# A change to a kernel

A Trainium2 kernel in Tile for eight cores. Each change is traced through the code before it is run; then its result is given, and at the end why.

## The inputs

From the reference program:

~~~python
kernel_name = 'mk_decoder_postln_d1_seqx_r8_bb1ab0'
~~~

The reference program's inputs, by name, type and shape, before any split over the cores:

~~~text
x: bfloat16 [128, 64, 128]
ctx_1024: bfloat16 [128, 64, 128]
L0_attn_norm_scale: bfloat16 [128]
L0_attn_in_w: bfloat16 [128, 512]
L0_attn_in_b: bfloat16 [512]
L0_attn_conv_w: bfloat16 [4, 256]
L0_attn_conv_b: bfloat16 [256]
L0_attn_xproj_w: bfloat16 [256, 96]
L0_attn_dt_w: bfloat16 [64, 256]
L0_attn_dt_b: bfloat16 [256]
L0_attn_A_log: bfloat16 [256, 16]
L0_attn_D: bfloat16 [256]
L0_attn_out_w: bfloat16 [256, 128]
L0_attn_out_b: bfloat16 [128]
L0_xattn_Wq: bfloat16 [128, 128]
L0_xattn_bq: bfloat16 [128]
L0_xattn_Wk: bfloat16 [128, 128]
L0_xattn_bk: bfloat16 [128]
L0_xattn_Wv: bfloat16 [128, 128]
L0_xattn_bv: bfloat16 [128]
L0_xattn_Wo: bfloat16 [128, 128]
L0_xattn_bo: bfloat16 [128]
L0_ffn_w_router: bfloat16 [8, 128]
L0_ffn_wg: bfloat16 [8, 128, 176]
L0_ffn_wu: bfloat16 [8, 128, 176]
L0_ffn_wd: bfloat16 [8, 176, 128]
L0_ffn_wg_s: bfloat16 [128, 176]
L0_ffn_wu_s: bfloat16 [128, 176]
L0_ffn_wd_s: bfloat16 [176, 128]
~~~

## The kernel

This version passes the check below.

~~~python
import ml_dtypes
import numpy as np
import concourse.bass as bass
from concourse import mybir
BF = mybir.dt.bfloat16
F16 = mybir.dt.float16
F32 = mybir.dt.float32
ACT = mybir.ActivationFunctionType
OP = mybir.AluOpType
AX = mybir.AxisListType
T = 64
P = "L0_attn_"
X = "L0_xattn_"
M = "L0_ffn_"
def input_shard_spec():
    ax = ("core_a", "core_b", "hbm")
    return {"x": (ax, None, None), "ctx_1024": (ax, None, None)}
def _consts():
    p = np.arange(128)
    parts = {}
    parts["ident"] = np.eye(128)
    parts["maskb"] = -(p[:, None] % 8 == np.arange(8)[None]).astype(np.float32)
    parts["id64"] = (p[:, None] % 64 == np.arange(64)[None]).astype(np.float32)
    parts["nblk"] = -(p[:, None] // 64 == p[None] // 64).astype(np.float32)
    parts["maskc"] = (p[:, None] // 16 == np.arange(8)[None]).astype(np.float32)
    s0 = np.zeros((128, 128))
    s0[0] = 1
    parts["sel0"] = s0
    ind = np.zeros((128, T, 8))
    for k in range(4):
        ind[k, max(0, 3 - k):] = 1
    ind[32] = 1
    parts["ind"] = ind.reshape(128, -1)
    se = np.zeros((128, 8, 128))
    for e in range(8):
        se[e, e] = 1
    parts["sele"] = se.reshape(128, -1)
    out = []
    for names in (("ident", "maskc", "sel0", "ind", "sele"), ("ident", "maskb", "id64", "nblk")):
        off, cols, o = {}, [], 0
        for k in names:
            off[k] = (o, parts[k].shape[1])
            o += parts[k].shape[1]
            cols.append(parts[k])
        out.append((np.concatenate(cols, 1), off))
    return out
def kernel(tc, ins, outs):
    nc = tc.nc
    out = outs[0]
    V, S, G, PE = nc.vector, nc.scalar, nc.gpsimd, nc.tensor
    x_d, ctx_d = ins["x"], ins["ctx_1024"]
    (arr, off), (arrb, offb) = _consts()
    table = nc.inline_tensor(arr.astype(np.float16))
    tableb = nc.inline_tensor(arrb.astype(ml_dtypes.bfloat16))
    TN = "h (p j) d -> p h j d"
    with tc.sbuf_pool(name="w", bufs=1) as wp, tc.sbuf_pool(name="a", bufs=1) as ap_, \
            tc.psum_pool(name="ps", bufs=1) as pp, \
            tc.tile_pool(name="dr", bufs=1, space=bass.MemoryType.DRAM) as dp, \
            nc.allow_non_contiguous_dma(reason="small per-partition vectors"):
        def W(shape, dt, name):
            return wp.tile(shape, dt, name=name, tag=name)
        def PS(shape=(128, 512), dt=F32, tag="ar"):
            return pp.tile(list(shape), dt, name="ps_" + tag, tag=tag, bufs=1 if tag[0] == "y" else 2)
        def BIG(shape, dt, name):
            return ap_.tile(shape, dt, name=name, tag=name[:3], bufs=3)
        def T2(shape, dt, name):
            return ap_.tile(shape, dt, name=name, tag="t2k", bufs=5)
        def SM(shape, name, bufs=2):
            return ap_.tile(shape, F32, name=name, tag=name, bufs=bufs)
        dma = nc.sync.dma_start
        dma2 = nc.scalar.dma_start
        cst = W([128, arr.shape[1]], F16, "cst")
        cstb = W([128, arrb.shape[1]], BF, "cstb")
        def C(name):
            o, n = off[name]
            return cst[:, o:o + n]
        def CB(name):
            o, n = offb[name]
            return cstb[:, o:o + n]
        def flat(t):
            return t.rearrange("p a c -> p (a c)")
        xt = W([128, 2, 4, 128], BF, "xt")
        dma(out=xt[:], in_=x_d[:, :, :].rearrange("(h b) t d -> h (b t) d", h=2).rearrange(TN, j=4))
        c1 = off["ident"][1] + off["maskc"][1]
        c2 = c1 + off["sel0"][1] + off["ind"][1]
        dma2(out=cst[:, 0:c1], in_=table[:, 0:c1])
        in_w = W([128, 512], BF, "in_w")
        dma(out=in_w[:], in_=ins[P + "in_w"][:, :])
        nsc = W([128, 1], BF, "nsc")
        dma(out=nsc[:], in_=ins[P + "norm_scale"][:].rearrange("(p o) -> p o", o=1))
        cwb = T2([128, 4, 256], BF, "cwb")
        dma(out=cwb[:], in_=ins[P + "conv_w"][:, :].rearrange("k i -> (k i)").partition_broadcast(128).rearrange("p (k i) -> p k i", k=4))
        cw4 = W([4, 256], BF, "cw4")
        G.dma_start(out=cw4[:], in_=ins[P + "conv_w"][:, :])
        ib4 = W([4, 256], BF, "ib4")
        G.dma_start(out=ib4[:], in_=ins[P + "in_b"][0:256].partition_broadcast(4))
        bias_r = W([1, 512], BF, "bias_r")
        G.dma_start(out=bias_r[0:1, 0:256], in_=ins[P + "conv_b"][:].rearrange("(o i) -> o i", o=1))
        G.dma_start(out=bias_r[0:1, 256:512], in_=ins[P + "in_b"][256:512].rearrange("(o i) -> o i", o=1))
        dma(out=cst[:, c1:c2], in_=table[:, c1:c2])
        dma(out=cstb[:], in_=tableb[:, :])
        al = W([128, 256], BF, "al")
        dma(out=al[:], in_=ins[P + "A_log"][:, :].rearrange("(l g) n -> l (g n)", l=16).unsqueeze(1).to_broadcast([16, 8, 256]))
        xw = W([128, 2, 96], BF, "xw")
        dma(out=xw[:], in_=ins[P + "xproj_w"][:, :].rearrange("(p k) c -> p k c", k=2))
        dtw = W([97, 256], BF, "dtw")
        V.memset(dtw[64:96], 0.0)
        dma(out=dtw[0:64], in_=ins[P + "dt_w"][:, :])
        dma(out=dtw[96:97], in_=ins[P + "dt_b"][:].rearrange("(o i) -> o i", o=1))
        Dv = W([128, 2], BF, "Dv")
        dma(out=Dv[:], in_=ins[P + "D"][:].rearrange("(p k) -> p k", k=2))
        ow = W([128, 2, 128], BF, "ow")
        dma(out=ow[:], in_=ins[P + "out_w"][:, :].rearrange("(p k) c -> p k c", k=2))
        brow = W([128, 3, 4, 128], BF, "brow")
        G.memset(brow[:], 0.0)
        for k, nme in enumerate((P + "out_b", X + "bo", X + "bv")):
            dma(out=brow[0:1, k], in_=ins[nme][:].partition_broadcast(4).rearrange("(o a) c -> o a c", o=1))
        wr4 = W([128, 4, 128], BF, "wr4")
        for k, nme in enumerate(("Wq", "Wk", "Wv", "Wo")):
            dma(out=wr4[:, k], in_=ins[X + nme][:, :])
        bqk = W([128, 2], BF, "bqk")
        for k, nme in enumerate(("bq", "bk")):
            dma(out=bqk[:, k:k + 1], in_=ins[X + nme][:].rearrange("(p o) -> p o", o=1))
        ct = W([128, 2, 4, 128], BF, "ct")
        dma(out=ct[:], in_=ctx_d[:, :, :].rearrange("(h b) t d -> h (b t) d", h=2).rearrange(TN, j=4))
        dma(out=cst[:, c2:], in_=table[:, c2:])
        wrt = W([8, 128], BF, "wrt")
        dma(out=wrt[:], in_=ins[M + "w_router"][:, :])
        biasw = W([128, 512], F16, "biasw")
        Dz = [[W([128, 8, 16, 64], F16, f"Dz{h}{w}") for w in range(2)] for h in range(2)]
        Kz = [t[0] for t in Dz]
        def late(h, o, n):
            return Dz[h][1][:].rearrange("p a b c -> p (a b c)")[:, o:o + n].bitcast(BF)
        mo = [0]
        def moe_w(n):
            o = mo[0]
            mo[0] += n * 128
            return late(0, o, n * 128).rearrange("p (a c) -> p a c", c=128)
        mh = W([128, 8], F32, "mh")
        V.memset(mh[:], -0.5)
        def rstd(dst, var, eps):
            n = var.shape[-1]
            tmp = SM([128, n], "rs_t%d" % n)
            V.tensor_scalar(tmp[:], var, eps, None, OP.add)
            G.tensor_tensor(dst, tmp[:], mh[:, :n], OP.pow)
        st = [dict(), dict()]
        G.memzero(biasw[:].bitcast(mybir.dt.uint32))
        for w in range(2):
            for h in range(2):
                G.memzero(Dz[h][w][:].rearrange("p a b c -> p (a b c)").bitcast(mybir.dt.uint32))
        def rms(h):
            sq = T2([128, 4, 128], F32, "sq")
            for j in range(4):
                V.scalar_tensor_tensor(out=sq[:, j], in0=xt[:, h, j], scalar=1.0 / 128, in1=xt[:, h, j],
                                       op0=OP.mult, op1=OP.mult, accum_out=ss[:, h * 4 + j:h * 4 + j + 1])
        pwu = PS(tag="s1")
        for k in range(9):
            PE.matmul(pwu[:], xt[:, 0, 0], flat(xt[:, 0]), start=True, stop=True)
        ss = W([128, 8], F32, "ss")
        rms(0)
        rms(1)
        rs = W([128, 8], F32, "rs")
        V.tensor_scalar(ss[:], ss[:], 1e-6, None, OP.add)
        S.sqrt(rs[:], ss[:])
        V.reciprocal(rs[:], rs[:])
        nscf = W([128, 1], F32, "nscf")
        V.tensor_copy(nscf[:], nsc[:])
        w1 = T2([128, 512], F32, "w1")
        V.tensor_scalar(w1[:], in_w[:], nscf[:, 0:1], None, OP.mult)
        wc = W([128, 4, 256], F16, "wc")
        for k in range(4):
            V.tensor_tensor(wc[:, k], w1[:, 0:256], cwb[:, k], OP.mult)
        wgt = W([128, 256], F16, "wgt")
        V.tensor_copy(wgt[:], w1[:, 256:512])
        V.tensor_tensor(biasw[0:4, 0:256], cw4[:], ib4[:], OP.mult)
        V.tensor_copy(biasw[32:33, :], bias_r[:])
        def pre1(h):
            d = st[h]
            xn = ap_.tile([128, 4, 128], F16, name="xn", tag="tA", bufs=2)
            pt = PS((128, 512), F16, f"y{h}")
            for j in range(4):
                V.tensor_scalar(xn[:, j], xt[:, h, j], rs[:, h * 4 + j:h * 4 + j + 1], None, OP.mult)
                PE.transpose(pt[:, j * 128:(j + 1) * 128], xn[:, j], C("ident"))
            xnT = W([128, 24 + 512], F16, f"xnT{h}")
            V.memset(xnT[:, 0:24], 0.0)
            S.copy(xnT[:, 24:].rearrange("p (tq j b) -> p j b tq", j=4, b=8), pt[:].rearrange("p (j b tq) -> p j b tq", j=4, b=8))
            conv = W([128, 2, 512], F16, f"conv{h}")
            gate = W([128, 2, 512], F16, f"gate{h}")
            for k in range(2):
                pc = PS(tag="ar")
                for q in range(4):
                    PE.matmul(pc[:], wc[:, q, k::2], xnT[:, 8 * q:8 * q + 512], start=(q == 0), stop=False)
                PE.matmul(pc[:], biasw[:, k:256:2], C("ind"), start=False, stop=True)
                S.activation(conv[:, k], pc[:], ACT.Silu)
            d.update(conv=conv, gate=gate, xnT=xnT)
        def pre1g(h):
            d = st[h]
            for k in range(2):
                pg = PS(tag="ar")
                PE.matmul(pg[:], wgt[:, k::2], d["xnT"][:, 24:], start=True, stop=False)
                PE.matmul(pg[:], biasw[:, 256 + k::2], C("ind"), start=False, stop=True)
                S.activation(d["gate"][:, k], pg[:], ACT.Silu)
        def pre2(h):
            d = st[h]
            conv = d["conv"]
            px = PS((96, 512), tag=f"s{h}")
            for k in range(2):
                PE.matmul(px[:], xw[:, k], conv[:, k], start=(k == 0), stop=(k == 1))
            xp = W([97, 512], F16, f"xp{h}")
            V.memset(xp[96:97], 1.0)
            S.copy(xp[0:96], px[:])
            dT = T2([128, 2, 512], F16, "dT")
            scr = d["scr"] = dp.tile([128, 16, 2, 32], F16, name=f"scr{h}", tag=f"scr{h}")
            for k in range(2):
                pd = PS(tag=f"s{h}")
                PE.matmul(pd[:], dtw[:, k::2], xp[:].rearrange("p (w t b) -> p w b t", w=2, b=8), start=True, stop=True)
                S.activation(dT[:, k], pd[:], ACT.Softplus)
                dma(out=scr[:, :, k, :], in_=dT[:, k].rearrange("p (b t) -> p b t", t=32))
            d["dT"] = dT
        def load_dz(h, w):
            src = st[h]["scr"][:, w * 8:(w + 1) * 8].rearrange("(l a) b c t -> l b a (c t)", l=16)
            for l in range(16):
                (dma if w or l % 8 in (0, 1, 3, 5, 6) else G.dma_start)(out=Dz[h][w][l * 8:l * 8 + 8, :, l, :], in_=src[l])
        def pre3a(h):
            d = st[h]
            conv = d["conv"]
            pb = PS((128, 4, 32), tag=f"y{h}")
            for j in range(4):
                for k in range(2):
                    PE.matmul(pb[:, j], conv[:, k, j * 128:(j + 1) * 128], xw[:, k, 64:96], start=(j == 0 and k == 0),
                              stop=(j == 3 and k == 1), skip_group_check=True)
            bc = W([128, 4, 32], F16, f"bc{h}")
            V.tensor_copy(bc[:], pb[:])
            pc = PS(tag="ar")
            for k in range(2):
                PE.matmul(pc[:], xwc[:, k].rearrange("p b n -> p (b n)"), conv[:, k], start=(k == 0), stop=(k == 1))
            Cz = W([128, 64, 8], F16, f"Cz{h}")
            V.tensor_tensor(Cz[:], pc[:].rearrange("p (t b) -> p t b", b=8),
                            C("maskc").unsqueeze(1).to_broadcast([128, 64, 8]), OP.mult)
            d.update(Cz=Cz, bc=bc, Bz=[])
        def pre3(h):
            d = st[h]
            conv = d["conv"]
            uT = T2([128, 2, 512], F16, "uT")
            for k in range(2):
                V.tensor_tensor(uT[:, k].rearrange("p (w t b) -> p w t b", w=2, b=8), conv[:, k].rearrange("p (w t b) -> p w t b", w=2, b=8),
                                d["dT"][:, k].rearrange("p (w b t) -> p w t b", w=2, b=8), OP.mult)
            u = W([128, 4, 256], F16, f"u{h}")
            pu = PS((128, 1024), F16, f"y{h}")
            for j in range(4):
                for k in range(2):
                    PE.transpose(pu[:, j * 256 + k * 128: j * 256 + (k + 1) * 128], uT[:, k, j * 128:(j + 1) * 128], C("ident"))
            S.copy(u[:].rearrange("p j i -> p (j i)"), pu[:])
            d.update(u=u)
        def bz(h, j):
            d = st[h]
            t = ap_.tile([128, 128, 16], F16, name="Bz", tag="Bz", bufs=4)
            d["Bz"].append(t)
            for q in range(2):
                (V if j == 0 else G).tensor_tensor(
                    t[:, q * 64:(q + 1) * 64], C("ident")[:, q * 64:(q + 1) * 64].unsqueeze(2).to_broadcast([128, 64, 16]),
                    d["bc"][:, j, 0:16].unsqueeze(1).to_broadcast([128, 64, 16]), OP.mult)
        def mkucb(h):
            d = st[h]
            cbm = SM([128, 4, 16], "cbm")
            V.tensor_tensor(cbm[:], d["bc"][:, :, 0:16], d["bc"][:, :, 16:32], OP.mult)
            cb = SM([128, 4], "cb")
            V.tensor_reduce(cb[:], cbm[:], AX.X, OP.add)
            ucb = W([128, 4, 256], F16, f"ucb{h}")
            for j in range(4):
                V.tensor_scalar(ucb[:, j], d["u"][:, j], cb[:, j:j + 1], None, OP.mult)
            d["ucb"] = ucb
            d["ssm"] = W([128, 2, 512], F16, f"ssm{h}")
        CH = [(8 * c, 8) for c in range(8)]
        def dA_at(h, t):
            for c, (t0, n) in enumerate(CH):
                if t < t0 + n:
                    return st[h]["dA"][c][:, t - t0]
        def argexp(h, c):
            d = st[h]
            t0, n = CH[c]
            dA = BIG([128, 8, 256], F16, f"dA{h}_{c}")
            d.setdefault("dA", []).append(dA)
            for g2 in range(4):
                k, a0 = g2 // 2, g2 % 2 * 4
                tt = k * 32 + t0 % 32
                pa = PS(tag="ar")
                for q in range(4):
                    a = a0 + q
                    PE.matmul(pa[:, q * 128:(q + 1) * 128], Az[:, a * 2 + k].rearrange("p b n -> p (b n)"),
                              Dz[h][t0 // 32][:, a, :, tt:tt + n], start=(q == 0), stop=(q == 3), skip_group_check=True)
                S.activation(dA[:].rearrange("p t (k l a) -> p k a l t", k=2, l=16)[:, k, a0:a0 + 4],
                             pa[:].rearrange("p (a l t) -> p a l t", a=4, l=16), ACT.Exp)
                yield
        def rec_dbx(h, t):
            d = st[h]
            s = PS((128, 256), F32, f"s{h}")
            j, tl = t // 16, t % 16
            PE.matmul(s[:], d["Bz"][j][:, tl * 8:tl * 8 + 8, :].rearrange("p b n -> p (b n)"), d["u"][:, j], start=True, stop=(t == 0))
            d["s", t] = s
        def rec_step(h, t):
            d = st[h]
            if t < T - 1:
                if t == 0:
                    rec_dbx(h, 0)
                s = d.pop(("s", t))
                if t > 0:
                    PE.matmul(s[:], C("ident"), dA_at(h, t), start=False, stop=True)
                if t + 1 < T - 1:
                    rec_dbx(h, t + 1)
                sl = dA_at(h, t + 1)
                V.tensor_tensor(sl, s[:], sl, OP.mult)
            c, tl = t // 16, t % 16
            if tl == 0:
                py = d["py"] = PS((128, 2, 128), tag=f"y{h}")
                for k in range(2):
                    PE.matmul(py[:, k], dD[:, k], d["conv"][:, k, c * 128:(c + 1) * 128], start=(k == 0), stop=False, skip_group_check=True)
            py = d["py"]
            if tl == 8:
                for k in range(2):
                    PE.matmul(py[:, k], d["ucb"][:, c, k * 128:(k + 1) * 128], C("ident"), start=False, stop=False, skip_group_check=True)
            if t > 0:
                for k in range(2):
                    PE.matmul(py[:, k, tl * 8:tl * 8 + 8], dA_at(h, t)[:, k * 128:(k + 1) * 128], d["Cz"][:, t],
                              start=False, stop=(tl == 15 and k == 1), skip_group_check=True)
            if tl == 15:
                V.tensor_tensor(d["ssm"][:].rearrange("p k (b t) -> p k t b", b=8)[:, :, c * 16:(c + 1) * 16],
                                py[:].rearrange("p k (t b) -> p k t b", b=8),
                                d["gate"][:, :, c * 128:(c + 1) * 128].rearrange("p k (t b) -> p k t b", b=8), OP.mult)
        wT = W([128, 4, 128], BF, "wT")
        Vb = W([128, 8, 16, 2, 9], F16, "Vb")
        kT = T2([128, 16, 64], F16, "kT")
        def kv():
            pw = PS((128, 512), BF, "ar")
            for k in range(4):
                PE.transpose(pw[:, k * 128:(k + 1) * 128], wr4[:, k], CB("ident"))
            S.copy(wT[:].rearrange("p a c -> p (a c)"), pw[:])
            yield
            for h in range(2):
                pt = PS((128, 512), BF, "ar")
                for j in range(4):
                    PE.transpose(pt[:, j * 128:(j + 1) * 128], ct[:, h, j], CB("ident"))
                ctT = ap_.tile([128, 512], BF, name="ctT", tag="tA", bufs=2)
                S.copy(ctT[:].rearrange("p (q j) -> p j q", j=4), pt[:].rearrange("p (j q) -> p j q", j=4))
                yield
                pk = PS(tag="ar")
                PE.matmul(pk[:], wT[:, 1], ctT[:], start=True, stop=True)
                S.activation(kT[:, h * 8:(h + 1) * 8].rearrange("p b k -> p (b k)"), pk[:], ACT.Identity, bias=bqkf[:, 1:2])
                yield
                pv = PS((128, 4, 128), tag="ar")
                PE.matmul(pv[:].rearrange("p a c -> p (a c)"), C("sel0"), brow[:, 2].rearrange("p a c -> p (a c)"), start=True, stop=False, skip_group_check=True)
                for j in range(4):
                    PE.matmul(pv[:, j], ctT[:, j * 128:(j + 1) * 128], wT[:, 2], start=False, stop=(j == 3), skip_group_check=True)
                for b2 in range(2):
                    sl = slice(b2 * 64, (b2 + 1) * 64)
                    S.copy(Vb[sl, h * 4:(h + 1) * 4, :, b2, 0:8], pv[sl].rearrange("p j (a e) -> p j a e", e=8))
                yield
        def layernorm(ps, dst):
            stt = SM([128, 4, 6], "stt")
            mv = SM([128, 4, 2], "mv")
            for j in range(4):
                V.bn_stats(stt[:, j], ps[:, j])
                V.bn_aggr(mv[:, j], stt[:, j])
            rs = SM([128, 4], "lrs")
            rstd(rs[:], mv[:, :, 1], 1e-5)
            for j in range(4):
                V.tensor_scalar(dst[:, j], ps[:, j], mv[:, j, 0:1], rs[:, j:j + 1], OP.subtract, OP.mult)
        def transpose4(src, name, tag):
            pt = PS((128, 512), F16, tag)
            for j in range(4):
                PE.transpose(pt[:, j * 128:(j + 1) * 128], src[:, j], C("ident"))
            o = ap_.tile([128, 512], F16, name=name, tag={"x1T": "tA"}.get(name, name), bufs=2)
            S.copy(o[:].rearrange("p (q j) -> p j q", j=4), pt[:].rearrange("p (j q) -> p j q", j=4))
            return o
        def attn(h):
            d = st[h]
            Y, SS = f"y{h}", f"s{h}"
            pr = PS((128, 4, 128), tag=Y)
            PE.matmul(flat(pr[:]), C("ident"), flat(xt[:, h]), start=True, stop=False, skip_group_check=True)
            PE.matmul(flat(pr[:]), C("sel0"), flat(brow[:, 0]), start=False, stop=False, skip_group_check=True)
            for j in range(4):
                for k in range(2):
                    PE.matmul(pr[:, j], d["ssm"][:, k, j::4], ow[:, k], start=False,
                              stop=(j == 3 and k == 1), skip_group_check=True)
            x1 = ap_.tile([128, 4, 128], F16, name="x1", tag="x1", bufs=2)
            layernorm(pr, x1)
            x1T = transpose4(x1, "x1T", Y)
            pq = PS(tag=Y)
            PE.matmul(pq[:], wT[:, 0], x1T[:], start=True, stop=True)
            qT = ap_.tile([128, 512], F16, name="qT", tag="qT", bufs=2)
            V.tensor_scalar(qT[:], pq[:], bqkf[:, 0:1], 1.0 / np.sqrt(8.0), OP.add, OP.mult)
            at = T2([64, 8, 16, 8], F16, "at")
            for j in range(4):
                mx = ap_.tile([128, 16], BF, name="mx", tag=f"mx{h}", bufs=2)
                po = PS((64, 16, 2, 9), tag=Y)
                for q in range(2):
                    ps_ = PS((128, 8, 64), tag=SS)
                    for b2 in range(2):
                        b = j * 2 + b2
                        PE.matmul(flat(ps_[b2 * 64:(b2 + 1) * 64]), qT[:, b * 64:(b + 1) * 64],
                                  flat(Kz[h][:, b, q * 8:(q + 1) * 8]), start=True, stop=True)
                    mq = mx[:, q * 8:(q + 1) * 8]
                    V.tensor_reduce(mq, ps_[:], AX.X, OP.max)
                    md = ap_.tile([128, 8, 64], BF, name="md", tag=f"md{h}", bufs=2)
                    G.tensor_tensor(md[:], CB("id64").unsqueeze(1).to_broadcast([128, 8, 64]),
                                    mq.unsqueeze(2).to_broadcast([128, 8, 64]), OP.mult)
                    ps_ = PS((128, 8, 64), tag=SS)
                    for a in range(8):
                        for b2 in range(2):
                            b = j * 2 + b2
                            PE.matmul(ps_[b2 * 64:(b2 + 1) * 64, a], Kz[h][:, b, q * 8 + a], qT[:, b * 64:(b + 1) * 64],
                                      start=(a == 0), stop=False, skip_group_check=True)
                    PE.matmul(flat(ps_[:]), CB("nblk"), flat(md[:]), start=False, stop=True, skip_group_check=True)
                    pT = ap_.tile([128, 8, 64], F16, name="pT", tag=f"pT{h}", bufs=2)
                    S.activation(flat(pT[:]), flat(ps_[:]), ACT.Exp)
                    for a in range(8):
                        PE.matmul(po[:, q * 8 + a], pT[:, a], Vb[:, h * 4 + j, q * 8 + a], start=(q + a == 0),
                                  stop=(q == 1 and a == 7), skip_group_check=True)
                    d["pT"] = pT
                rc = ap_.tile([64, 16, 2], F32, name="rc", tag=f"rc{h}", bufs=2)
                V.reciprocal(rc[:], po[:, :, :, 8])
                for b2 in range(2):
                    V.tensor_tensor(at[:, j * 2 + b2], po[:, :, b2, 0:8], rc[:, :, b2].unsqueeze(2).to_broadcast([64, 16, 8]), OP.mult)
                yield
            pt = PS((128, 512), F16, Y)
            for b in range(8):
                PE.transpose(pt[:, b * 64:(b + 1) * 64], at[:, b].rearrange("p a e -> p (a e)"), C("ident")[0:64, 0:64])
            aT = ap_.tile([128, 512], F16, name="aT", tag="tA", bufs=2)
            S.copy(aT[:], pt[:])
            p2 = PS((128, 4, 128), tag=Y)
            PE.matmul(flat(p2[:]), C("ident"), flat(x1[:]), start=True, stop=False, skip_group_check=True)
            PE.matmul(flat(p2[:]), C("sel0"), flat(brow[:, 1]), start=False, stop=False, skip_group_check=True)
            for j in range(4):
                PE.matmul(p2[:, j], aT[:, j::4], wT[:, 3], start=False, stop=(j == 3), skip_group_check=True)
            x2 = ap_.tile([128, 4, 128], F16, name="x2", tag="x2", bufs=2)
            layernorm(p2, x2)
            d["x2"] = x2
            yield
        wrT = W([128, 8], BF, "wrT")
        wgA = moe_w(9)
        wuA = moe_w(9)
        wgB = moe_w(5)
        wuB = moe_w(10)
        wdA = moe_w(9)
        wdB = moe_w(5)
        cwz = [W([128, 512], F16, f"cwz{h}") for h in range(2)]
        def moe(h):
            d = st[h]
            x2 = d["x2"]
            x2T = transpose4(x2, "x2T", f"s{h}")
            pl = PS((128, 4, 8), tag=f"s{h}")
            for j in range(4):
                PE.matmul(pl[:, j], x2T[:, j * 128:(j + 1) * 128], wrT[:], start=(j == 0), stop=(j == 3), skip_group_check=True)
            lg = SM([128, 4, 8], "lg")
            V.tensor_copy(lg[:], pl[:])
            m8 = SM([128, 4, 8], "m8")
            for j in range(4):
                V.max(m8[:, j], lg[:, j])
            ex = SM([128, 4, 8], "ex")
            V.tensor_tensor(ex[:], lg[:], m8[:, :, 0:1].to_broadcast([128, 4, 8]), OP.subtract)
            S.activation(flat(ex[:]), flat(ex[:]), ACT.Exp)
            z = SM([128, 4], "z")
            V.tensor_reduce(z[:], ex[:], AX.X, OP.add)
            V.reciprocal(z[:], z[:])
            msk = SM([128, 4, 8], "msk")
            V.tensor_tensor(msk[:], lg[:], m8[:, :, 1:2].to_broadcast([128, 4, 8]), OP.is_ge)
            V.tensor_tensor(ex[:], ex[:], z[:].unsqueeze(2).to_broadcast([128, 4, 8]), OP.mult)
            V.tensor_tensor(ex[:], ex[:], msk[:], OP.mult)
            z2 = SM([128, 4], "z2")
            V.tensor_reduce(z2[:], ex[:], AX.X, OP.add)
            V.tensor_scalar(z2[:], z2[:], 1e-20, None, OP.add)
            V.reciprocal(z2[:], z2[:])
            cw = ap_.tile([128, 4, 8], F16, name="cw", tag="cw", bufs=2)
            V.tensor_tensor(cw[:], ex[:], z2[:].unsqueeze(2).to_broadcast([128, 4, 8]), OP.mult)
            pt = PS((8, 512), F16, f"s{h}")
            for j in range(4):
                PE.transpose(pt[:, j * 128:(j + 1) * 128], cw[:, j], C("ident"))
            V.tensor_copy(cwz[h][0:8, :], pt[:])
            yield
            xeb = [ap_.tile([128, 4, 512], F16, name="xe", tag="Bz", bufs=4) for _ in range(2)]
            xe = [xeb[e // 4][:, e % 4] for e in range(8)] + [x2T[:]]
            py = PS((128, 4, 128), tag=f"y{h}")
            for j in range(4):
                PE.matmul(py[:, j], x2T[:, j::4], C("ident"), start=(j == 0), stop=False, skip_group_check=True)
            blocks = [(wgA[:, 8], [(wuA[:, 8], 8)], wdA[:, 8]), (wgB[:, 4], [(wuB[:, 8], 8)], wdB[:, 4])]
            for e in range(8):
                blocks.append((wgA[:, e], [(wuA[:, e], e)], wdA[:, e]))
                if e % 2 == 1:
                    k = e // 2
                    blocks.append((wgB[:, k], [(wuB[:, e - 1], e - 1), (wuB[:, e], e)], wdB[:, k]))
            def mkxe(e):
                pb = PS(tag="ar")
                PE.matmul(pb[:], C("sele")[:, e * 128:(e + 1) * 128], cwz[h][:], start=True, stop=True)
                if e % 2 == 0:
                    V.tensor_tensor(xe[e], x2T[:], pb[:], OP.mult)
                else:
                    cb_ = ap_.tile([128, 512], F16, name="cbs", tag="cbs", bufs=2)
                    S.copy(cb_[:], pb[:])
                    V.tensor_tensor(xe[e], x2T[:], cb_[:], OP.mult)
            nx = 0
            for i, (wg, us, wd) in enumerate(blocks):
                pg = PS(tag=f"s{h}")
                PE.matmul(pg[:], wg, x2T[:], start=True, stop=True)
                sg = ap_.tile([128, 512], F16, name="sg", tag="sg", bufs=3)
                if i < 3:
                    S.copy(sg[:, 0:1], st[1]["pT"][:, 7, 63:64])
                S.activation(sg[:], pg[:], ACT.Silu)
                pu = PS(tag="ar")
                for q, (wu, e) in enumerate(us):
                    PE.matmul(pu[:], wu, xe[e], start=(q == 0), stop=(q == len(us) - 1))
                if nx < 8:
                    mkxe(nx)
                    nx += 1
                hd = ap_.tile([128, 512], F16, name="hd", tag="hd", bufs=3)
                V.tensor_tensor(hd[:], pu[:], sg[:], OP.mult)
                for j in range(4):
                    PE.matmul(py[:, j], hd[:, j::4], wd, start=False,
                              stop=(i == len(blocks) - 1 and j == 3), skip_group_check=True)
                yield
            o = W([128, 4, 128], BF, f"o{h}")
            layernorm(py, o)
            every = late(1, h * 4096, 4096).rearrange("p (r f) -> p r f", r=8)
            with tc.collective(replica_groups=[list(range(8))], shared_outs=[every], sems=1) as cc:
                (recv,) = cc.sems
                cc.remote_dma_broadcast_einops(every, flat(o[:]), remote_sem=recv, repeat="R p f -> S p R f")
                cc.wait_inc(recv, 16, acquire=[every])
            dst = out[:, :, :].rearrange("(r h b) t c -> h r (b t) c", r=8, h=2)[h].rearrange("r (p j) c -> p r (j c)", j=4)
            for r in range(0, 8, 2):
                (dma if r % 4 else dma2)(out=dst[:, r:r + 2], in_=every[:, r:r + 2])
            yield
        def run(*gens):
            gens = list(gens)
            while gens:
                for g in list(gens):
                    if next(g, "end") == "end":
                        gens.remove(g)
        alc = W([128, 256], F32, "alc")
        V.tensor_scalar(alc[:], al[:], 85.0, None, OP.min)
        ae = W([128, 16, 16], F32, "ae")
        S.activation(ae[:].rearrange("p g n -> p (g n)"), alc[:], ACT.Exp)
        Az = W([128, 16, 8, 16], BF, "Az")
        for q in range(2):
            G.tensor_tensor(Az[:, q::2], ae[:, q::2].unsqueeze(2).to_broadcast([128, 8, 8, 16]),
                                          CB("maskb").unsqueeze(1).unsqueeze(3).to_broadcast([128, 8, 8, 16]), OP.mult)
        for h in range(2):
            pre1(h)
        xwc = W([128, 2, 8, 16], BF, "xwc")
        V.tensor_copy(xwc[:], xw[:, :, 80:96].unsqueeze(2).to_broadcast([128, 2, 8, 16]))
        for h in range(2):
            pre2(h)
        for w in range(2):
            for h in range(2):
                load_dz(h, w)
        for h in range(2):
            pre3a(h)
        bz(0, 0)
        pre3(0)
        bz(1, 0)
        pre3(1)
        dD = W([128, 2, 128], BF, "dD")
        Dvf = W([128, 2], F32, "Dvf")
        V.tensor_copy(Dvf[:], Dv[:])
        for k in range(2):
            V.tensor_scalar(dD[:, k], CB("ident"), Dvf[:, k:k + 1], None, OP.mult)
        for h in range(2):
            mkucb(h)
        for t in cwz:
            G.memzero(t[:].bitcast(mybir.dt.uint32))
        G.memset(Vb[:], 0.0)
        for b2 in range(2):
            G.memset(Vb[b2 * 64:(b2 + 1) * 64, :, :, b2, 8:9], 1.0)
        bqkf = W([128, 2], F32, "bqkf")
        G.tensor_copy(bqkf[:], bqk[:])
        def moe_weights():
            for t in (wgB, wuB, wdB):
                G.memzero(flat(t[:]).bitcast(mybir.dt.uint32))
            for (dst, dstB, nme) in ((wgA, wgB, "wg"), (wuA, wuB, "wu")):
                src = ins[M + nme][:, :, :].rearrange("e h i -> h e i")
                ss = ins[M + nme + "_s"][:, :]
                dma(out=dst[:, 0:8], in_=src[:, :, 0:128])
                dma(out=dst[:, 8], in_=ss[:, 0:128])
                for par in range(2):
                    if nme == "wg":
                        dma(out=dstB[:, 0:4, par * 64:par * 64 + 48], in_=src[:, par::2, 128:176])
                    else:
                        dma(out=dstB[:, par:8:2, par * 64:par * 64 + 48], in_=src[:, par::2, 128:176])
                dma(out=dstB[:, (4 if nme == "wg" else 8), 0:48], in_=ss[:, 128:176])
            sd = ins[M + "wd"][:, :, :].rearrange("e i h -> i e h")
            sds = ins[M + "wd_s"][:, :]
            dma(out=wdA[:, 0:8], in_=sd[0:128])
            dma(out=wdA[:, 8], in_=sds[0:128])
            for par in range(2):
                dma(out=wdB[par * 64:par * 64 + 48, 0:4], in_=sd[128:176, par::2])
            dma(out=wdB[0:48, 4], in_=sds[128:176])
        def load_kz(h):
            for a in range(16):
                (dma if a % 2 else G.dma_start)(out=Kz[h][a * 8:a * 8 + 8, :, a, :], in_=kT[a * 8:a * 8 + 8, h * 8:(h + 1) * 8])
        def bg(h):
            for c in range(1, len(CH)):
                if c == 2:
                    S.copy(st[h]["gate"][:, :, 0:1], st[h]["dA"][1][:, 0, 0:2].unsqueeze(2))
                    pre1g(h)
                yield from argexp(h, c)
                if c == 4:
                    if h == 0:
                        yield from kv()
                        pt = PS((128, 8), BF, "ar")
                        PE.transpose(pt[:], wrt[:], CB("ident")[0:8, 0:8])
                        S.copy(wrT[:], pt[:])
                    load_kz(h)
        run(argexp(0, 0))
        run(argexp(1, 0))
        LAG = 16
        work = [bg(0), bg(1)]
        for p in range(T + LAG):
            for h in range(2):
                t = p - h * LAG
                if 0 <= t < T:
                    if t % 16 == 0 and t + 16 < T:
                        bz(h, t // 16 + 1)
                    rec_step(h, t)
                    next(work[h], None)
        for w in work:
            for _ in w:
                pass
        moe_weights()
        run(attn(0))
        run(attn(1))
        run(moe(0), moe(1))
~~~

## The check

Each version is built for the chip and then run in the instruction-level simulator with its race detector on. The run must end, and the outputs must be finite and agree with the reference within bounds. A version can fail by a data race, a semaphore race, a deadlock, NaN or inf, wrong values, a read of memory that it has not written, or a refusal by the build. The simulator fills memory that was never written with NaN and refuses most reads of bytes that still belong to an earlier tile. Tile gives a tile its slot at its first write; tiles of one tag take their slots in the order in which the code first writes them, while other ready work may be reordered; a deadlock over slots is found when the kernel is built.

## Change 1, to the kernel above

~~~diff
--- before.py
+++ after.py
@@ -363,8 +363,13 @@
                 V.bn_aggr(mv[:, j], stt[:, j])
             rs = SM([128, 4], "lrs")
             rstd(rs[:], mv[:, :, 1], 1e-5)
-            for j in range(4):
-                V.tensor_scalar(dst[:, j], ps[:, j], mv[:, j, 0:1], rs[:, j:j + 1], OP.subtract, OP.mult)
+            nb = SM([128, 4], "lnb")
+            V.scalar_tensor_tensor(out=nb[:], in0=mv[:, :, 0], scalar=-1.0, in1=rs[:], op0=OP.mult, op1=OP.mult)
+            for j in range(4):
+                if j % 2:
+                    V.tensor_scalar(dst[:, j], ps[:, j], mv[:, j, 0:1], rs[:, j:j + 1], OP.subtract, OP.mult)
+                else:
+                    S.activation(dst[:, j], ps[:, j], ACT.Identity, bias=nb[:, j:j + 1], scale=rs[:, j:j + 1])
         def transpose4(src, name, tag):
             pt = PS((128, 512), F16, tag)
             for j in range(4):
@@ -384,43 +389,55 @@
                               stop=(j == 3 and k == 1), skip_group_check=True)
             x1 = ap_.tile([128, 4, 128], F16, name="x1", tag="x1", bufs=2)
             layernorm(pr, x1)
+            yield
             x1T = transpose4(x1, "x1T", Y)
             pq = PS(tag=Y)
             PE.matmul(pq[:], wT[:, 0], x1T[:], start=True, stop=True)
             qT = ap_.tile([128, 512], F16, name="qT", tag="qT", bufs=2)
             V.tensor_scalar(qT[:], pq[:], bqkf[:, 0:1], 1.0 / np.sqrt(8.0), OP.add, OP.mult)
             at = T2([64, 8, 16, 8], F16, "at")
-            for j in range(4):
-                mx = ap_.tile([128, 16], BF, name="mx", tag=f"mx{h}", bufs=2)
-                po = PS((64, 16, 2, 9), tag=Y)
-                for q in range(2):
-                    ps_ = PS((128, 8, 64), tag=SS)
+            yield
+            def scores(u):
+                j, q = u // 2, u % 2
+                ps_ = PS((128, 8, 64), tag=SS)
+                for b2 in range(2):
+                    b = j * 2 + b2
+                    PE.matmul(flat(ps_[b2 * 64:(b2 + 1) * 64]), qT[:, b * 64:(b + 1) * 64],
+                              flat(Kz[h][:, b, q * 8:(q + 1) * 8]), start=True, stop=True)
+                mx = ap_.tile([128, 8], BF, name="mx", tag=f"mx{h}", bufs=2)
+                V.tensor_reduce(mx[:], ps_[:], AX.X, OP.max)
+                md = ap_.tile([128, 8, 64], BF, name="md", tag=f"md{h}", bufs=2)
+                G.tensor_tensor(md[:], CB("id64").unsqueeze(1).to_broadcast([128, 8, 64]),
+                                mx[:].unsqueeze(2).to_broadcast([128, 8, 64]), OP.mult)
+                return md
+            md = scores(0)
+            yield
+            po = None
+            for u in range(8):
+                j, q = u // 2, u % 2
+                nxt = scores(u + 1) if u < 7 else None
+                ps_ = PS((128, 8, 64), tag=SS)
+                for a in range(8):
                     for b2 in range(2):
                         b = j * 2 + b2
-                        PE.matmul(flat(ps_[b2 * 64:(b2 + 1) * 64]), qT[:, b * 64:(b + 1) * 64],
-                                  flat(Kz[h][:, b, q * 8:(q + 1) * 8]), start=True, stop=True)
-                    mq = mx[:, q * 8:(q + 1) * 8]
-                    V.tensor_reduce(mq, ps_[:], AX.X, OP.max)
-                    md = ap_.tile([128, 8, 64], BF, name="md", tag=f"md{h}", bufs=2)
-                    G.tensor_tensor(md[:], CB("id64").unsqueeze(1).to_broadcast([128, 8, 64]),
-                                    mq.unsqueeze(2).to_broadcast([128, 8, 64]), OP.mult)
-                    ps_ = PS((128, 8, 64), tag=SS)
-                    for a in range(8):
-                        for b2 in range(2):
-                            b = j * 2 + b2
-                            PE.matmul(ps_[b2 * 64:(b2 + 1) * 64, a], Kz[h][:, b, q * 8 + a], qT[:, b * 64:(b + 1) * 64],
-                                      start=(a == 0), stop=False, skip_group_check=True)
-                    PE.matmul(flat(ps_[:]), CB("nblk"), flat(md[:]), start=False, stop=True, skip_group_check=True)
-                    pT = ap_.tile([128, 8, 64], F16, name="pT", tag=f"pT{h}", bufs=2)
-                    S.activation(flat(pT[:]), flat(ps_[:]), ACT.Exp)
-                    for a in range(8):
-                        PE.matmul(po[:, q * 8 + a], pT[:, a], Vb[:, h * 4 + j, q * 8 + a], start=(q + a == 0),
-                                  stop=(q == 1 and a == 7), skip_group_check=True)
-                    d["pT"] = pT
-                rc = ap_.tile([64, 16, 2], F32, name="rc", tag=f"rc{h}", bufs=2)
-                V.reciprocal(rc[:], po[:, :, :, 8])
-                for b2 in range(2):
-                    V.tensor_tensor(at[:, j * 2 + b2], po[:, :, b2, 0:8], rc[:, :, b2].unsqueeze(2).to_broadcast([64, 16, 8]), OP.mult)
+                        PE.matmul(ps_[b2 * 64:(b2 + 1) * 64, a], Kz[h][:, b, q * 8 + a], qT[:, b * 64:(b + 1) * 64],
+                                  start=(a == 0), stop=False, skip_group_check=True)
+                PE.matmul(flat(ps_[:]), CB("nblk"), flat(md[:]), start=False, stop=True, skip_group_check=True)
+                pT = ap_.tile([128, 8, 64], F16, name="pT", tag=f"pT{h}", bufs=2)
+                S.activation(flat(pT[:]), flat(ps_[:]), ACT.Exp)
+                yield
+                if q == 0:
+                    po = PS((64, 16, 2, 9), tag=Y)
+                for a in range(8):
+                    PE.matmul(po[:, q * 8 + a], pT[:, a], Vb[:, h * 4 + j, q * 8 + a], start=(q + a == 0),
+                              stop=(q == 1 and a == 7), skip_group_check=True)
+                d["pT"] = pT
+                md = nxt
+                if q == 1:
+                    rc = ap_.tile([64, 16, 2], F32, name="rc", tag=f"rc{h}", bufs=2)
+                    V.reciprocal(rc[:], po[:, :, :, 8])
+                    for b2 in range(2):
+                        V.tensor_tensor(at[:, j * 2 + b2], po[:, :, b2, 0:8], rc[:, :, b2].unsqueeze(2).to_broadcast([64, 16, 8]), OP.mult)
                 yield
             pt = PS((128, 512), F16, Y)
             for b in range(8):
@@ -610,7 +627,7 @@
                     load_kz(h)
         run(argexp(0, 0))
         run(argexp(1, 0))
-        LAG = 16
+        LAG = 4
         work = [bg(0), bg(1)]
         for p in range(T + LAG):
             for h in range(2):
@@ -624,6 +641,5 @@
             for _ in w:
                 pass
         moe_weights()
-        run(attn(0))
-        run(attn(1))
+        run(attn(0), attn(1))
         run(moe(0), moe(1))
~~~

### Trace

1. The diff, hunk by hunk.
 - `layernorm`: a new tile `nb` (tag `lnb`, [128,4] F32, bufs 2). Columns j=0,2 go to `S.activation(... ACT.Identity, bias, scale)`, and j=1,3 stay on V.
 - `attn`: extra yields. `scores(u)` writes `ps_` (tag s{h}), `mx` (now [128,8]) and `md`. The loop over u=0..7 computes scores one unit ahead, and `po` (tag y{h}) is first written at q==0.
 - `LAG = 16` becomes `LAG = 4`, which changes the relative order of `rec_step`, `bz`, `bg(0)` and `bg(1)`. Tags involved are Bz, ar, dA0, dA1, tA and t2k, with buffers `kT`, `Vb` and `Kz`.
 - `run(attn(0)); run(attn(1))` becomes `run(attn(0), attn(1))`, sharing tags tA, x1, x2, qT, t2k, stt, mv, lrs, rs_t4 and lnb.

2. `layernorm`. `nb` = -mean*rs, and Identity computes rs*ps + nb = (ps-mean)*rs, the same value as the V form. `mv` and `rs` are written before `nb`, and `nb` before the activations. Bias and scale are [128,1] F32 SBUF operands. ACT reads PSUM and writes F16 or BF to SBUF, which is legal: the 4-byte rule concerns writes into PSUM. V and ACT alternate on one bank, and two engines there at once would be a collision by the Trainium skill's PSUM page; Tile's same-bank tracking between engines puts them in series. The growth is 64 bytes per partition. This closes.

3. Does the look-ahead in `attn` fill tag s{h} or `md` beyond two slots? The write order on s{h} is S0, S1, E0, S2, E1, and so on to S7, E6, E7. S1 takes the second slot, and E0 needs S0 released, which `V.tensor_reduce(mx[:], ps_[:]...)` does. S2 needs S1 released by its own reduce. E1 needs E0 released by the Exp. For `md`: md0 and md1 are live at E0; md2 is written after E0's `CB("nblk")` matmul in code order. At u=7 `nxt` is None. `mx` frees once `md` is made. No cycle results.

4. Tag y{h}, one slot: pr, pt, pq, po(j=0..3), pt, p2. po for j=1 is first written at u=2, after u=1 emitted the reciprocal and both `at` multiplies. Each predecessor's last reader precedes its successor. With both halves running, y0/y1 and s0/s1 are separate. Shared tags: x1(0), x1(1) take two slots; qT likewise; x1T(0), x1T(1) then aT(0), aT(1) in tA, each x1T being freed by its `pq` matmul. Two `at` tiles fit among five t2k slots. stt, mv and lrs have two slots each, freed within `layernorm`. This closes.

5. `LAG` and Bz, four slots. The order is now B(0,0), B(1,0), B(0,1) at p=0, B(1,1) at p=4, B(0,2) at p=16, B(1,2) at p=20, B(0,3) at p=32, B(1,3) at p=36. B(0,2) needs one early tile freed: B(0,0) is last read by `rec_dbx(0, 15)` at t=14, p=14. B(1,2) needs B(1,0), last read at t=14 of half 1, p=18. The rest have the same pattern. No cycle.

6. Tags dA{h} and ar. Chunk c begins at t=4(c-1) until `kv` shifts half 0; c=4 begins at t=12 while chunk 1 is read up to t=15. Its Exp therefore waits with `pa` held in ar. Does that close a cycle through half 1's ar tiles, now adjacent? Steps 13..15 use s{h} and y{h}, Bz and chunks 1 and 2 written earlier, and no later ar tile. The Exp is released eventually, so ar advances.

7. `kT` is shared across the halves: `kv()` runs only inside `bg(0)`, under `if h == 0`, whereas `load_kz(h)` runs in both. Does half 1's load still follow the write of its half of `kT`? `bg` gets one `next` per step of its own half.
 - c=1 yields at t=0..3, c=2 at t=4..7, c=3 at t=8..11, c=4 at t=12..15. At t=16 the code after `yield from argexp(h, 4)` runs.
 - Half 0, p=16: `kv` writes `wT`, yields. p=17: ctT for h=0. p=18: `kT[:, 0:8]`. p=19: `Vb` for h=0. p=20: ctT for h=1. p=21: `S.activation(kT[:, h * 8:(h + 1) * 8]...)` with h=1, writing `kT[:, 8:16]`.
 - Half 1, t=16 is p=20 at LAG 4: `load_kz(1)` runs, issuing sixteen DMAs with `in_=kT[a * 8:a * 8 + 8, h * 8:(h + 1) * 8]`, that is `kT[:, 8:16]`.
 At p=20 the inner loop does h=0 first, but that step only makes ctT. So the read is emitted one p before the write.

8. Check with the old lag: t=16 of half 1 was p=32, after p=21, so the load followed the write. The old lag was the only thing giving this order; no explicit dependency is written.

9. Could Tile reverse the pair? Tile builds its dependencies from traced order. A read traced before the write becomes a WAR edge, so the p=21 activation waits for the DMAs. No other line writes `kT[:, 8:16]`.

10. What do those bytes hold? `kT` takes a slot at its first write, p=18, covering columns 0:8 only. Tag t2k was first written by cwb, sq, sq, w1, dT, dT, uT, uT before kT, so with five slots kT, the ninth, reuses an earlier tile's slot. Columns 8:16 still hold another tile's bytes when the DMAs read them, and the simulator refuses such a read. It occurs long before `attn(1)` would use `Kz[1]` to give wrong scores.

11. Remaining places: `load_kz(0)` follows all of `kv` inside `bg(0)`. `Kz[1]` overwrites `Dz[1][0]`, last read by c=3, already emitted. `Vb` and `wT` are complete before `attn`.

12. Weighing: steps 2 to 6 leave no fault. Step 7's read is fixed by the traced order and so met on every schedule; the expected failure is a refused read of half of `kT` not yet written under that tile. Wrong values would only be a later effect.

Verdict before the run: it reads memory that it has not written, or goes out of bounds (chance of passing: 3 in 100).

### Result

The version read memory that it had not written, or went out of bounds.

~~~text
concourse.bass_interp.WorkerFailure: Worker process crashed during simulation: 1 (exit code 1), 2 (exit code 1), 3 (exit code 1), 4 (exit code 1), 5 (exit code 1), 6 (exit code 1), 7 (exit code 1), 8 (exit code 1)
Worker 1 raised RuntimeError: Attempt to read data for sbuf tensor kT_209 (id: 41) accessed memory that's potentially conflicting with
- w1_196 (line 67, id: 36)
(The other workers' errors are in this exception's `raised`, and on stderr.)
~~~

## Trying a fix

Steps 7 and 10 found it: `kT_209` (id 41) is `kT`, the ninth `t2k` tile, and `w1_196` (id 36, line 67) the fourth, whose slot it reuses. `load_kz(1)` reads columns 8:16 at p=20; loading both halves after `kv()` supplies the missing order at any lag.

~~~diff
--- before.py
+++ after.py
@@ -625,5 +625,6 @@
                         PE.transpose(pt[:], wrt[:], CB("ident")[0:8, 0:8])
                         S.copy(wrT[:], pt[:])
-                    load_kz(h)
+                        for k in range(2):
+                            load_kz(k)
         run(argexp(0, 0))
         run(argexp(1, 0))
~~~

Both loads are traced at p=23, after the p=21 write of `kT[:, 8:16]`. `Kz[1]` overwrites `Dz[1][0]`, whose last reader, chunk 3 of half 1, is traced at p=12 to 15, so Tile orders that too. No tile, slot or yield is added. The main risk is a fault in the interleaved attention or the Identity form of `layernorm` that the first failure hid; the count of slots shows none. Chance of passing: 89 in 100.

The patched version passed the check.

The run confirms that the patch cures the fault with `LAG = 4` and the interleaved attention kept; it was not run on a chip. "At any lag" is false: `load_kz(1)` at p=23 must also follow half 1's chunk 3, traced up to p=LAG+11, so lags above 11 would overwrite `Dz[1][0]` too early. Only that load's earlier place is given up. Inside `kv()`, after the second `kT` write, would do too.

## Why change 1 failed

The rule that decides the case comes from the check: most reads of bytes still belonging to an earlier tile are refused, this DMA read among them. Before the change, the long lag alone protected these lines, since half 1 reached its load only after half 0 had traced both writes.

A chip would be harmed too, by the code: with the read traced first, `Kz[1]` would receive stale bytes and half 1's scores would be wrong (not run).

The trace in hindsight. Steps 7 and 10 decided it, and both recount correctly. The result agrees with steps 9 and 10: the early read was refused, and Tile did not move it after the write. Steps 2 to 6, on `layernorm`, slots under look-ahead, the short lag and `run(attn(0), attn(1))`, are supported by the patched version, which keeps those changes. The trace named no second fault, and the runs showed none. The effect on scores in step 10 is not run.

To carry over. When a change alters the lag between two interleaved generators, recount the step at which one reads a tile that the other writes, because the old lag may have been the only thing that put the write first.
